# A change to a kernel

A Trainium2 kernel in raw Bass. Each change is traced through the code before it is run; then its result is given, and at the end why.

## The inputs

From the reference program:

~~~python
kernel_name = 'mk_adj_ffn_d1_adj_r2_d910b6'
~~~

The reference program's inputs, by name, type and shape:

~~~text
x: float32 [64, 128, 128]
adj: float32 [64, 128, 128]
L0_gnn_Wv: float32 [128, 128]
L0_gnn_bv: float32 [128]
L0_gnn_Wk: float32 [128, 128]
L0_gnn_bk: float32 [128]
L0_gnn_Wq: float32 [128, 128]
L0_gnn_bq: float32 [128]
L0_gnn_Wo: float32 [128, 128]
L0_gnn_bo: float32 [128]
L0_ffn_Wr: float32 [128, 8]
L0_ffn_br: float32 [8]
L0_ffn_W1: float32 [8, 128, 256]
L0_ffn_b1: float32 [8, 256]
L0_ffn_W2: float32 [8, 256, 128]
L0_ffn_b2: float32 [8, 128]
L0_ffn_gamma: float32 [128]
L0_ffn_beta: float32 [128]
~~~

## The kernel

This version passes the check below. Parts that the changes do not touch are left out, as marked.

~~~python
from contextlib import ExitStack
import concourse.bass as bass
from concourse import mybir
F32 = mybir.dt.float32
I32 = mybir.dt.int32
U32 = mybir.dt.uint32
ALU = mybir.AluOpType
ACT = mybir.ActivationFunctionType
AX = mybir.AxisListType
P = 128
G = 4
TOP = 2
NEG = 9000000000000000.0
LN_EPS = 1e-5
RSQRT_MAGIC = float(0x5F3759DF)
NEWTONS = 3
CHAIN1 = 4
CHAIN2 = 4 + 3 * NEWTONS
CAPACITY_FACTOR = 1.25
# ... lines 20 to 25 stand in the diff
def run_steps(engine, body, first, loop_from, loop_to, end):
    for s in range(first, loop_from):
        body(0, s)
    with engine.Fori(loop_from // 2, loop_to // 2) as i:
        body(i, 0)
        body(i, 1)
    for s in range(loop_to, end):
        body(0, s)
def build(nc, x, adj, Wv, bv, Wk, bk, Wq, bq, Wo, bo, Wr, br, W1, b1, W2, b2, gamma, beta, out):
    GRAPHS, NODES, D = x.shape
    E, _, FF = W1.shape
    FC = FF // P
    GROUPS = GRAPHS // G
    GD = G * D
    W1C = FF + FC
    CAPACITY = float(-(-GRAPHS * NODES * CAPACITY_FACTOR // E))
    assert NODES == P and D == P and FF % P == 0 and GRAPHS % (2 * G) == 0
    def live(g):
        return not isinstance(g, int) or 0 <= g < GROUPS
# ... lines 45 to 50 left out
    with ctx:
# ... lines 52 to 55 left out
        def sem(name):
            return ctx.enter_context(nc.semaphore(name))
        x_res = sb("x_res", [P, GRAPHS * D])
        xl_res = sb("xl_res", [P, GRAPHS * D])
        xlT_res = sb("xlT_res", [P, GRAPHS * P])
# ... lines 61 to 67 left out
        gamma_bc = sb("gamma_bc", [P, D])
        beta_bc = sb("beta_bc", [P, D])
# ... lines 70 to 74 left out
        ident = sb("ident", [P, P])
        ones = sb("ones", [P, W1C])
# ... lines 77 to 83 left out
        neg_mask = sb("neg_mask", [P, GD])
        score = sb("score", [P, GD])
# ... lines 86 to 88 left out
        xl = sb("xl", [P, 2, GD])
# ... lines 90 to 92 left out
        mean_sum = sb("mean_sum", [P, GRAPHS])
        stats = sb("stats", [P, 2, 2 * G, 6])
        mv = sb("mv", [P, 2, 2 * G, 2])
        neg_mean = sb("neg_mean", [P, 2, 2 * G])
        rstd = sb("rstd", [P, 2, 2 * G])
# ... lines 98 to 104 left out
        rt = sb("rt", [GRAPHS, 16, E])
        r1 = sb("r1", [GRAPHS, 16])
        top_at = sb("top_at", [GRAPHS, E], U32)
        picked = sb("picked", [GRAPHS, 2 * TOP])
        picked_diag = sb("picked_diag", [GRAPHS, 2 * TOP, GRAPHS])
        w_bc = sb("w_bc", [P, TOP, GRAPHS])
        w1_at = sb("w1_at", [1, GRAPHS * TOP], I32)
        w2_at = sb("w2_at", [1, GRAPHS * TOP], I32)
# ... lines 113 to 117 left out
        neg_mr = sb("neg_mr", [P, G])
        b_p, b_t, b_s, b_y, b_q, b_k, b_v, b_w = (bank("bank_" + n) for n in "ptsyqkvw")
        h_banks, y_banks = (b_q, b_k, b_p, b_y), (b_v, b_w, b_s, b_t)
        x_in = [sem(f"x_in{n}") for n in range(2)]
        adj_in = [sem(f"adj_in{n}") for n in range(2)]
        qkv_w_in, wo_in, rows_in, late_w_in, w1_in, w2_in = (
            sem(n) for n in ("qkv_w_in", "wo_in", "rows_in", "late_w_in", "w1_in", "w2_in"))
        zeroed, ident_ready, const_ready = sem("zeroed"), sem("ident_ready"), sem("const_ready")
        cols_in_psum, cols_ready = sem("cols_in_psum"), sem("cols_ready")
        stats1_done, stats2_done = sem("stats1_done"), sem("stats2_done")
        centred = [sem("xn_centred"), sem("xl_centred")]
        ln_chain, log_ready, guess_ready, ln_ready = (
            sem("ln_chain"), sem("log_ready"), sem("guess_ready"), sem("ln_ready"))
        xn_ready, xnT_in_psum, xnT_ready = sem("xn_ready"), sem("xnT_in_psum"), sem("xnT_ready")
        q_in_psum, k_in_psum, v_in_psum = sem("q_in_psum"), sem("k_in_psum"), sem("v_in_psum")
        q_ready, k_ready, v_ready = sem("q_ready"), sem("k_ready"), sem("v_ready")
        vw_in_psum, vw_ready = sem("vw_in_psum"), sem("vw_ready")
        scores_in_psum, scores_masked = sem("scores_in_psum"), sem("scores_masked")
        neg_mask_ready, score_ready, max_ready = (
            sem("neg_mask_ready"), sem("score_ready"), sem("max_ready"))
        prob_ready, probT_in_psum, probT_ready = (
            sem("prob_ready"), sem("probT_in_psum"), sem("probT_ready"))
        rden_ready, y_in_psum, rel_ready, x1_ready = (
# ... lines 141 to 146 stand in the diff
        bias2_ready, bias2_out = sem("bias2_ready"), sem("bias2_out")
        bias2_in = [sem(f"bias2_in{n}") for n in range(2)]
        w1_picked, h_in_psum, gelu_done, e_in_psum = (
            sem("w1_picked"), sem("h_in_psum"), sem("gelu_done"), sem("e_in_psum"))
        res_ready = sem("group_res_ready")
        z0_done, z_done, zstats_done = sem("z0_done"), sem("z_done"), sem("zstats_done")
        ln2_chain, ln2_ready, unit_ready = (
# ... lines 154 to 159 stand in the diff
            return tensor[:, bass.ds(b * D, D)]
        def places(engine, table, first, graphs, stride):
            at = table[0:1, bass.ds(first * TOP, graphs * TOP)]
            _, values = nc.values_load_multi_w_load_instructions(
                at, engines=[engine], min_val=0, max_val=(E - 1) * stride,
                skip_runtime_bounds_check_because="top-2 of E experts")
            return values
        def by_graph(ap):
            return ap.rearrange("p (g n) -> p g n", g=G)
        def repeat(ap, times):
            return ap.unsqueeze(1).broadcast_to([ap.shape[0], times, ap.shape[1]])
        block = ctx.enter_context(nc.Block())
        @block.sync
        def _(sp):
            x_v = x.rearrange("b n d -> n b d")
            adj_v = adj.rearrange("b n m -> n b m")
            def load_x(i):
                for n in range(2):
                    wait(sp, x_in[n], 16 * i)
                    after(sp, x_in[n], i, 16)
                    sp.dma_start(by_graph(group(x_res, 2 * i + n)),
                                 x_v[:, bass.ds((2 * i + n) * G, G), :]).then_inc(x_in[n], 16)
            def load_adj(i):
                for n in range(2):
                    g = 2 * i + n
                    wait(sp, adj_in[n], 16 * i)
                    wait(sp, neg_mask_ready, g - 1)
                    wait(sp, scores_masked, g - 1)
                    after(sp, adj_in[n], i, 16)
                    sp.dma_start(by_graph(adj_sb[:, n, :]),
                                 adj_v[:, bass.ds(g * G, G), :]).then_inc(adj_in[n], 16)
# ... lines 191 to 193 left out
            sp.dma_start(wo_sb[:, :], Wo).then_inc(wo_in, 16)
            sp.dma_start(bo_bc[:, :], bo.unsqueeze(0).broadcast_to([P, D])).then_inc(wo_in, 16)
            load_x(2)
            load_adj(1)
            sp.dma_start(wr_sb[:, :], Wr).then_inc(late_w_in, 16)
            sp.dma_start(br_bc[:, :], br.unsqueeze(0).broadcast_to([GRAPHS, E])).then_inc(late_w_in, 16)
            sp.dma_start(b2_sb[:, :], b2).then_inc(late_w_in, 16)
            for dst, src in ((gamma_bc, gamma), (beta_bc, beta)):
                sp.dma_start(dst[:, :], src.unsqueeze(0).broadcast_to([P, D])).then_inc(late_w_in, 16)
# ... lines 203 to 206 left out
            sp.dma_start(w1v[:, :, 0:FF], W1.rearrange("e d f -> d e f")).then_inc(w1_in, 16)
            sp.dma_start(w2_sb[:, :].rearrange("p (e c d) -> p e c d", e=E, c=FC),
                         W2.rearrange("e (c p) d -> p e c d", p=P)).then_inc(w2_in, 16)
            sp.wait_ge(bias2_ready, 1)
            sp.dma_start(bias2_dram, bias2[:, :]).then_inc(bias2_out, 16)
            sp.wait_ge(bias2_out, 16)
            bias2_v = bias2_dram.rearrange("(g b) d -> g (b d)", b=G)
            def load_bias2(i):
                for n in range(2):
                    wait(sp, bias2_in[n], 16 * i)
                    after(sp, bias2_in[n], i, 16)
                    sp.dma_start(group(b2bc, 2 * i + n), bias2_v[bass.ds(2 * i + n, 1), :]
                                 .broadcast_to([P, GD])).then_inc(bias2_in[n], 16)
            load_bias2(0)
            with sp.Fori(1, GROUPS // 2) as i:
                load_bias2(i)
            out_v = out.rearrange("b n d -> n b d")
            def store(g):
                sp.wait_ge(final_ready, g + 1)
# ... lines 226 to 234 stand in the diff
            nc.gpsimd.memset(ones[:, :], 1.0).then_inc(const_ready, 1)
            nc.gpsimd.iota(iota_e[:, :], pattern=[[1, E]], base=0, channel_multiplier=0,
                           allow_small_or_imprecise_dtypes=True).then_inc(const_ready, 1)
            pool.wait_ge(zeroed, 1)
            nc.gpsimd.affine_select(out=ident[:, :], in_=ident[:, :], compare_op=ALU.not_equal,
                                    fill=1.0, base=0, pattern=[[-1, P]],
                                    channel_multiplier=1).then_inc(ident_ready, 1)
            for dst, src in ((wq_sb, Wq), (wk_sb, Wk), (wv_sb, Wv)):
                pool.dma_start(dst[:, :], src).then_inc(qkv_w_in, 16)
            def normalise(dst, g, par, ln, ready):
                def each(ap):
                    return ap[:, par, ln * G:(ln + 1) * G].unsqueeze(2).broadcast_to([P, G, D])
                nc.gpsimd.tensor_tensor(by_graph(dst), by_graph(group(x_res, g)), each(neg_mean),
                                        ALU.add).then_inc(centred[ln], 1)
                wait(pool, centred[ln], g + 1)
                nc.gpsimd.tensor_tensor(by_graph(dst), by_graph(dst), each(rstd),
                                        ALU.mult).then_inc(ready, 1)
            def step(i, c):
                s = 2 * i + c
                g = s + 1
                if live(g):
                    wait(pool, ln_ready, g + 1)
# ... lines 257 to 263 stand in the diff
                                            ALU.add).then_inc(score_ready, 1)
                if live(s):
# ... lines 266 to 272 stand in the diff
                    normalise(xl[:, (c + 1) % 2, :], g, c % 2, 1, xl_ready)
                g = s
                if live(g):
                    nc.gpsimd.tensor_scalar(neg_mask[:, :], adj_sb[:, c % 2, :], -1.0, NEG,
                                            ALU.add, ALU.mult).then_inc(neg_mask_ready, 1)
            run_steps(pool, step, -1, 6, 14, GROUPS + 3)
            pool.wait_ge(experts_ready, 1)
            pool.wait_ge(w1_in, 16)
            pool.wait_ge(cols_ready, 2)
            def pick(g, j, at):
                b = g * G + j
                wait(pool, gelu_done, b - G + 1)
                for k in range(TOP):
                    last = nc.gpsimd.tensor_tensor(w1_pick[:, j, k, :],
                                                   w1_sb[:, bass.ds(at[j * TOP + k], W1C)],
                                                   ones[:, :], ALU.mult)
                last.then_inc(w1_picked, 1)
            def residual(i, c):
# ... lines 291 to 293 left out
                nc.gpsimd.tensor_tensor(group(xl_res, g), group(xl_res, g), group(b2bc, g),
                                        ALU.add).then_inc(res_ready, 1)
            def group_step(i, c):
                at = places(mybir.EngineType.Pool, w1_at, (2 * i + c) * G, G, W1C)
                for j in range(G):
                    pick(2 * i + c, j, at)
                if isinstance(i, int) and i == c == 0:
                    for n in range(2):
# ... lines 302 to 307 stand in the diff
            for n, src in enumerate((bq, bk, bv)):
                act.dma_start(bias_rows[n:n + 1, :], src.unsqueeze(0)).then_inc(rows_in, 16)
            act.dma_start(bias_rows[3:NROWS, :],
                          b1.rearrange("e (c p) -> (e c) p", p=P)).then_inc(rows_in, 16)
            def relu_of(dst, src, n, ready):
                nc.scalar.activation(dst[:, :], src[:, :], ACT.Relu,
                                     bias=bias_cols[:, n:n + 1]).then_inc(ready, 1)
            def step(i, c):
                s = 2 * i + c
                g = s
                if live(g):
                    act.wait_ge(xnT_in_psum, g + 1)
                    wait(act, v_in_psum, g)
                    nc.scalar.activation(xnT[:, :], b_t[:, :], ACT.Copy).then_inc(xnT_ready, 1)
                g = s - 2
                if live(g):
# ... lines 324 to 326 left out
                if chained(s):
                    lo, hi = ln_columns(s)
                    act.wait_ge(ln_chain, CHAIN1 * (s + 2) + 2)
                    wait(act, ln_ready, s + 2)
                    nc.scalar.activation(log_var[:, lo:hi], var_eps[:, lo:hi],
                                         ACT.Ln).then_inc(log_ready, 1)
                    act.wait_ge(log_ready, s + 3)
                    nc.scalar.activation(rough[:, lo:hi], log_var[:, lo:hi], ACT.Exp,
                                         scale=-0.5).then_inc(guess_ready, 1)
                g = s - 4
                if live(g):
# ... lines 338 to 344 stand in the diff
                if live(g):
                    act.wait_ge(q_in_psum, g + 1)
                    if isinstance(g, int) and g == 0:
                        act.wait_ge(cols_ready, 1)
                    wait(act, scores_in_psum, g)
                    relu_of(qT, b_q, 0, q_ready)
                g = s - 2
                if live(g):
# ... lines 353 to 355 left out
                    for j in range(G):
                        last = nc.scalar.activation(rel[:, j * D:(j + 1) * D],
                                                    b_y[:, j * D:(j + 1) * D], ACT.Relu,
                                                    scale=rden[:, c % 2, j:j + 1])
# ... lines 360 to 368 left out
                if live(g):
# ... lines 370 to 372 left out
                    for j in range(G):
                        last = nc.scalar.activation(
                            prob[:, j * P:(j + 1) * P], score[:, j * P:(j + 1) * P], ACT.Exp,
                            bias=neg_max[:, (c + 1) % 2, j:j + 1],
                            accum_out=den[:, (c + 1) % 2, j:j + 1])
                    last.then_inc(prob_ready, 1)
            run_steps(act, step, -2, 6, 12, GROUPS + 4)
# ... lines 380 to 390 stand in the diff
                act.wait_ge(h_in_psum, b + 1)
                wait(act, e_in_psum, b - G + 1)
                for k in range(TOP):
                    for f in range(FC):
                        at = (k * FC + f) * P
                        last = nc.scalar.activation(
# ... lines 397 to 409 stand in the diff
                    if gelus:
                        gelu(g, j)
                    if units and j >= 2:
                        unit(g - 2, 2 * j - 4)
                        unit(g - 2, 2 * j - 3)
            group_step(0, True, False)
            group_step(1, True, False)
# ... lines 417 to 423 stand in the diff
                v, t, y = var_eps[:, lo:hi], newton_t[:, lo:hi], newton_y[:, lo:hi]
                dve.wait_ge(chain, base + n + 1)
                if n == 0:
                    op = nc.vector.tensor_scalar(halved[:, lo:hi], v.bitcast(I32), 1, None,
                                                 ALU.logical_shift_right)
                elif n == 1:
                    op = nc.vector.tensor_scalar(guess[:, lo:hi], halved[:, lo:hi], -1.0,
                                                 RSQRT_MAGIC, ALU.mult, ALU.add)
                else:
                    r, m = divmod(n - 2, 3)
                    prev = guess[:, lo:hi].bitcast(F32) if r == 0 else y
                    if m == 0:
                        op = nc.vector.tensor_tensor(t, prev, prev, ALU.mult)
                    elif m == 1:
                        op = nc.vector.scalar_tensor_tensor(t, t, -0.5, v, ALU.mult, ALU.mult)
# ... lines 439 to 443 left out
            def bias_columns():
                dve.wait_ge(cols_in_psum, 1)
                nc.vector.tensor_copy(bias_cols[:, :], b_t[:, 0:3]).then_inc(cols_ready, 1)
# ... lines 447 to 449 left out
            def step(i, c):
                s = 2 * i + c
                par, odd = c % 2, (c + 1) % 2
# ... lines 453 to 459 left out
                lo, hi = ln_columns(s)
                def refine(n):
# ... lines 462 to 464 left out
                    if n == 0:
                        dve.wait_ge(guess_ready, s + 3)
                        nc.vector.tensor_tensor(t, y, y, ALU.mult).then_inc(ln_chain, 1)
                    elif n == 1:
                        dve.wait_ge(ln_chain, CHAIN1 * (s + 2) + 3)
                        nc.vector.scalar_tensor_tensor(t, t, -0.5, v, ALU.mult,
                                                       ALU.mult).then_inc(ln_chain, 1)
                    else:
                        dve.wait_ge(ln_chain, CHAIN1 * (s + 2) + 4)
                        nc.vector.scalar_tensor_tensor(rstd[:, par, lo:hi], t, 1.5, y, ALU.add,
                                                       ALU.mult).then_inc(ln_ready, 1)
# ... lines 476 to 480 left out
                if chained(s):
                    wait(dve, xl_ready, s - 4)
                if live(s + 3):
                    dve.wait_ge(x_in[odd], 16 * (i + (c + 3) // 2 + 1))
                g = s - 2
                if live(g):
                    wait(dve, rel_ready, g - 1)
                    dve.wait_ge(prob_ready, g + 1)
                    nc.vector.reciprocal(rden[:, par, :], den[:, par, :]).then_inc(rden_ready, 1)
# ... lines 490 to 494 left out
                if chained(s):
                    dve.wait_ge(ln_chain, CHAIN1 * (s + 2) + 1)
                    nc.vector.tensor_scalar(var_eps[:, lo:hi], mv[:, par, lo:hi, 1], LN_EPS, None,
                                            ALU.add).then_inc(ln_chain, 1)
                    nc.vector.tensor_scalar(neg_mean[:, par, lo:hi], mv[:, par, lo:hi, 0], -1.0,
                                            None, ALU.mult)
                if isinstance(s, int) and s == -1:
                    bias_columns()
                g = s - 1
                if live(g):
                    wait(dve, y_in_psum, g - 1)
                    if isinstance(g, int) and g == 0:
                        dve.wait_ge(wo_in, 16 * 2)
                    dve.wait_ge(vw_in_psum, g + 1)
                    nc.vector.tensor_tensor(by_graph(vw[:, odd, :]), by_graph(b_w[:, :]),
                                            repeat(bo_bc[:, :], G), ALU.add).then_inc(vw_ready, 1)
                x_stats((1,))
                if live(g):
                    dve.wait_ge(adj_in[odd], 16 * (i + (c - 1) // 2 + 1))
                    wait(dve, prob_ready, g)
# ... lines 515 to 528 stand in the diff
                if live(g):
                    dve.wait_ge(rel_ready, g + 1)
# ... lines 531 to 553 stand in the diff
            dve.wait_ge(route_pe, 1)
            dve.wait_ge(late_w_in, 16 * 5)
            then(vec.scalar_tensor_tensor(rt[:, 0, :], b_s[0:GRAPHS, 0:E], 1.0 / NODES,
                                          br_bc[:, :], ALU.mult, ALU.add))
            then(vec.tensor_reduce(columns(0), rt[:, 0, :], AX.X, ALU.max, negate=True))
            dve.wait_ge(route_act, 1)
# ... lines 560 to 601 stand in the diff
                b = g * G + j
                by = y_banks[j]
                at = k * D
                if k == 0:
                    dve.wait_ge(e_in_psum, b + 1)
                    if j == 0:
# ... lines 608 to 610 left out
                vec.scalar_tensor_tensor(graph(xl_res, b), by[:, at:at + D],
                                         w_bc[:, k, bass.ds(b, 1)], graph(xl_res, b),
                                         ALU.mult, ALU.add).then_inc((z0_done, z_done)[k], 1)
            def z_stats(b, j):
                vec.bn_stats(stats[:, 0, j, :], graph(xl_res, b)).then_inc(zstats_done, 1)
# ... lines 616 to 619 left out
            def chain_op(g, n):
                base = CHAIN2 * g
                if n < 0:
                    dve.wait_ge(ln2_chain, base + 1)
                    vec.tensor_scalar(var_eps[:, 0:G], mv[:, 0, 0:G, 1], LN_EPS, None,
                                      ALU.add).then_inc(ln2_chain, 1)
                elif n < RSQRT_OPS:
                    if n == RSQRT_OPS - 1:
                        wait(dve, unit_ready, g)
                    rsqrt_op(n, ln2_chain, base + 1, 0, G, rstd[:, 0, 0:G], ln2_chain)
                else:
                    dve.wait_ge(ln2_chain, base + RSQRT_OPS + 2)
                    vec.scalar_tensor_tensor(neg_mr[:, :], mv[:, 0, 0:G, 0], -1.0, rstd[:, 0, 0:G],
                                             ALU.mult, ALU.mult).then_inc(ln2_ready, 1)
            def final(g, part):
                u, x1 = by_graph(group(xl_res, g)), by_graph(group(x_res, g))
                if part == 0:
                    dve.wait_ge(unit_ready, g + 1)
                    vec.tensor_tensor(u, u, repeat(gamma_bc[:, :], G), ALU.mult).then_inc(scaled, 1)
                elif part == 1:
                    vec.tensor_tensor(x1, x1, repeat(beta_bc[:, :], G), ALU.add).then_inc(shifted, 1)
                else:
                    dve.wait_ge(scaled, g + 1)
                    dve.wait_ge(shifted, g + 1)
                    vec.tensor_tensor(x1, x1, u, ALU.add).then_inc(final_ready, 1)
            def group_step(g, zs, chain, finals):
                if chain:
                    dve.wait_ge(zstats_done, g * G)
                n = -1
                for j in range(G):
                    if zs:
                        z_of(g, j, 0)
                    if chain and j == 0:
                        aggregate(g - 1)
                    if zs and j > 0:
                        dve.wait_ge(z_done, g * G + j)
                    if chain:
                        chain_op(g - 1, n)
                    if zs and j > 0:
                        z_stats(g * G + j - 1, j - 1)
                    if chain:
                        chain_op(g - 1, n + 1)
                    if zs:
                        z_of(g, j, 1)
                    if chain and n + 2 < RSQRT_OPS + 1:
                        chain_op(g - 1, n + 2)
                    n += 3
                    if finals and j in (1, 2):
                        final(g - 3, j - 1)
                if chain:
                    for n in range(n, RSQRT_OPS + 1):
                        chain_op(g - 1, n)
                if zs:
                    dve.wait_ge(z_done, g * G + G)
                if finals:
                    final(g - 3, 2)
                if zs:
                    z_stats(g * G + G - 1, G - 1)
# ... lines 678 to 688 stand in the diff
            pe.wait_ge(rows_in, 16 * 4)
            nc.tensor.transpose(b_t[:, 0:NROWS], bias_rows[:, :],
                                ident[0:NROWS, 0:NROWS]).then_inc(cols_in_psum, 1)
            pe.wait_ge(cols_ready, 2)
            pe.wait_ge(qkv_w_in, 16 * 3)
            def transposes(dst, src, done):
                for j in range(G):
                    op = nc.tensor.transpose(dst[:, j * P:(j + 1) * P], src[:, j * P:(j + 1) * P],
                                             ident[:, :])
                op.then_inc(done, 1)
            def products(dst, left, right, done):
                for j in range(G):
                    cut = slice(j * P, (j + 1) * P)
                    op = nc.tensor.matmul(dst[:, cut], left[:, cut],
                                          right[:, cut] if right.shape[-1] == GD else right,
                                          start=True, stop=True)
                op.then_inc(done, 1)
            def step(i, c):
                s = 2 * i + c
                g = s
                if live(g):
                    pe.wait_ge(xn_ready, g + 1)
                    wait(pe, xlT_ready, g - 4)
                    transposes(b_t, xn[:, c % 2, :], xnT_in_psum)
                g = s - 1
                if live(g):
                    pe.wait_ge(q_ready, g + 1)
                    pe.wait_ge(k_ready, g + 1)
                    wait(pe, scores_masked, g)
                    products(b_s, qT, kT, scores_in_psum)
                    if isinstance(g, int) and g == 0:
                        pe.wait_ge(wo_in, 16 * 2)
                    pe.wait_ge(v_ready, g + 1)
                    wait(pe, vw_ready, g)
                    products(b_w, vT, wo_sb[:, :], vw_in_psum)
                g = s - 2
                if live(g):
                    pe.wait_ge(prob_ready, g + 1)
# ... lines 727 to 734 stand in the diff
                        wait(pe, xlT_ready, g)
                    transposes(b_t, xl[:, c % 2, :], xlT_in_psum)
                def project(w, dst, done, free):
                    if live(s):
                        pe.wait_ge(xnT_ready, s + 1)
                        wait(pe, free, s)
                        nc.tensor.matmul(dst[:, :], w[:, :], xnT[:, :], start=True,
# ... lines 742 to 744 left out
                if live(g):
# ... lines 746 to 751 left out
            run_steps(pe, step, 0, 6, 16, GROUPS + 4)
            pe.wait_ge(mean_done, GROUPS)
            pe.wait_ge(late_w_in, 16 * 5)
            pe.wait_ge(const_ready, 2)
            nc.tensor.matmul(b_s[0:GRAPHS, 0:E], mean_sum[:, :], wr_sb[:, :], start=True,
                             stop=True).then_inc(route_pe, 1)
# ... lines 758 to 776 stand in the diff
                pe.wait_ge(w1_picked, b + 1)
                wait(pe, gelu_done, b - G + 1)
                for k in range(TOP):
                    for f in range(FC):
                        at = (k * FC + f) * P
                        op = nc.tensor.matmul(h_banks[j][:, at:at + P],
                                              w1_pick[:, j, k, f * P:(f + 1) * P],
                                              graph(xlT_res, b), start=True, stop=True)
                op.then_inc(h_in_psum, 1)
            def experts(b, j, at):
                pe.wait_ge(gelu_done, b + 1)
                wait(pe, z_done, b - G + 1)
                for k in range(TOP):
                    for f in range(FC):
                        op = nc.tensor.matmul(y_banks[j][:, k * D:(k + 1) * D],
                                              hT[:, j, (k * FC + f) * P:(k * FC + f + 1) * P],
                                              w2_sb[:, bass.ds(at[k] + f * D, D)],
                                              start=(f == 0), stop=(f == FC - 1))
                op.then_inc(e_in_psum, 1)
            LAG = 2
            def group_step(g, lagging):
# ... lines 798 to 803 stand in the diff
                        experts(g * G + j - LAG, (j - LAG) % G, at[n:n + TOP])
            group_step(0, False)
            group_step(1, True)
            with pe.Fori(2, GROUPS) as g:
                group_step(g, True)
            at = places(mybir.EngineType.PE, w2_at, GRAPHS - LAG, LAG, FC * D)
            for n in range(LAG):
                experts(GRAPHS - LAG + n, G - LAG + n, at[n * TOP:(n + 1) * TOP])
# ... lines 812 to 829 left out
~~~

## The check

Each version is built for the chip and then run in the instruction-level simulator with its race detector on. The run must end, and the outputs must be finite and agree with the reference within bounds. A version can fail by a data race, a semaphore race, a deadlock, NaN or inf, wrong values, a read of memory that it has not written, or a refusal by the build. The simulator fills memory that was never written with NaN and refuses most reads of bytes that still belong to an earlier tile.

## Change 1, to the kernel above

~~~diff
--- before.py
+++ after.py
@@ -20,6 +20,8 @@
 def wait(engine, semaphore, value):
     if not isinstance(value, int) or value > 0:
         engine.wait_ge(semaphore, value)
+def is_last(i, n):
+    return isinstance(i, int) and i == n - 1
 def after(engine, semaphore, i, value=1):
     if not isinstance(i, int):
         engine.wait_ge(semaphore, value)
@@ -141,6 +143,8 @@
             sem("rden_ready"), sem("y_in_psum"), sem("rel_ready"), sem("x1_ready"))
         xl_ready, xlT_in_psum, xlT_ready, mean_done = (
             sem("xl_ready"), sem("xlT_in_psum"), sem("xlT_ready"), sem("mean_done"))
+        last_score_ready, last_xl_ready = sem("last_score_ready"), sem("last_xl_ready")
+        mean_in_psum = sem("mean_in_psum")
         xl_saved = [sem(f"xl_saved{n}") for n in range(2)]
         route_pe, route_dve, route_act = sem("route_pe"), sem("route_dve"), sem("route_act")
         experts_ready = sem("experts_ready")
@@ -154,6 +158,9 @@
             sem("ln2_chain"), sem("group_ln2_ready"), sem("group_unit_ready"))
         scaled, shifted, final_ready, out_done = (
             sem("group_scaled"), sem("group_shifted"), sem("group_final_ready"), sem("out_done"))
+        late_scaled, late_shifted, late_final_ready = (
+            sem("late_scaled"), sem("late_shifted"), sem("late_final_ready"))
+        last_unit = sem("last_unit")
         def group(tensor, g):
             return tensor[:, bass.ds(g * GD, GD)]
         def graph(tensor, b):
@@ -226,9 +233,20 @@
                 after(sp, final_ready, g)
                 sp.dma_start(out_v[:, bass.ds(g * G, G), :],
                              by_graph(group(x_res, g))).then_inc(out_done, 16)
-            with sp.Fori(0, GROUPS) as g:
+            with sp.Fori(0, GROUPS - 4) as g:
                 store(g)
-            sp.wait_ge(out_done, 16 * GROUPS)
+            for n in range(3):
+                g = GROUPS - 4 + n
+                sp.wait_ge(late_final_ready, n + 1)
+                sp.dma_start(out_v[:, g * G:(g + 1) * G, :],
+                             by_graph(group(x_res, g))).then_inc(out_done, 16)
+            for n in range(2):
+                lo = GRAPHS - G + n * G // 2
+                sp.wait_ge(final_ready, GROUPS - 4 + n + 1)
+                sp.dma_start(out_v[:, lo:lo + G // 2, :],
+                             x_res[:, lo * D:(lo + G // 2) * D]
+                             .rearrange("p (g n) -> p g n", g=G // 2)).then_inc(out_done, 16)
+            sp.wait_ge(out_done, 16 * (GROUPS + 1))
         @block.gpsimd
         def _(pool):
             nc.gpsimd.memset(ident[:, :], 0.0).then_inc(zeroed, 1)
@@ -257,7 +275,7 @@
                     wait(pool, xnT_in_psum, g - 1)
                     normalise(xn[:, (c + 1) % 2, :], g, (c + 1) % 2, 0, xn_ready)
                 g = s - 1
-                if live(g):
+                if live(g) and not is_last(g, GROUPS):
                     wait(pool, scores_masked, g + 1)
                     wait(pool, neg_mask_ready, g + 1)
                     nc.gpsimd.tensor_tensor(score[:, :], score[:, :], neg_mask[:, :],
@@ -266,7 +284,7 @@
                     pool.wait_ge(adj_in[c % 2], 16 * (i + c // 2 + 1))
                     wait(pool, score_ready, s)
                 g = s - 3
-                if live(g):
+                if live(g) and not is_last(g, GROUPS):
                     wait(pool, ln_ready, g + 6)
                     wait(pool, xlT_in_psum, g - 1)
                     wait(pool, xl_saved[(c + 1) % 2], 16 * (i + (c - 3) // 2))
@@ -302,6 +320,28 @@
                         pool.wait_ge(xl_saved[n], 16 * (GROUPS // 2))
                 residual(i, c)
             run_steps(pool, group_step, 0, 2, GROUPS, GROUPS)
+            def scale(g):
+                pool.wait_ge(unit_ready, g + 1)
+                nc.gpsimd.tensor_tensor(by_graph(group(xl_res, g)), by_graph(group(xl_res, g)),
+                                        repeat(gamma_bc[:, :], G), ALU.mult).then_inc(late_scaled, 1)
+            def shift(g):
+                nc.gpsimd.tensor_tensor(by_graph(group(x_res, g)), by_graph(group(x_res, g)),
+                                        repeat(beta_bc[:, :], G), ALU.add).then_inc(late_shifted, 1)
+            def add(g, n):
+                pool.wait_ge(late_scaled, n)
+                if n < 3:
+                    pool.wait_ge(late_shifted, n)
+                else:
+                    pool.wait_ge(shifted, GROUPS - 4 + 1)
+                nc.gpsimd.tensor_tensor(group(x_res, g), group(x_res, g), group(xl_res, g),
+                                        ALU.add).then_inc(late_final_ready, 1)
+            for n in (1, 2):
+                shift(GROUPS - 5 + n)
+                scale(GROUPS - 5 + n)
+                add(GROUPS - 5 + n, n)
+            shift(GROUPS - 1)
+            scale(GROUPS - 2)
+            add(GROUPS - 2, 3)
         @block.scalar
         def _(act):
             nc.scalar.preload_act_table_set("natural_log_exp_and_others")
@@ -338,7 +378,10 @@
                     act.wait_ge(xlT_in_psum, g + 1)
                     nc.scalar.activation(group(xlT_res, g), b_t[:, :],
                                          ACT.Copy).then_inc(xlT_ready, 1)
-                    act.wait_ge(xl_ready, g + 1)
+                    if is_last(g, GROUPS):
+                        act.wait_ge(last_xl_ready, 1)
+                    else:
+                        act.wait_ge(xl_ready, g + 1)
                     act.dma_start(group(xl_res, g),
                                   xl[:, c % 2, :]).then_inc(xl_saved[c % 2], 16)
                 g = s
@@ -380,11 +423,12 @@
             act.wait_ge(route_dve, 2)
             nc.scalar.activation(rt[:, 1, :], rt[:, 0, :], ACT.Exp, bias=r1[:, 0:1],
                                  accum_out=r1[:, 1:2]).then_inc(route_act, 1)
-            act.wait_ge(route_dve, 9)
+            act.wait_ge(route_dve, 8)
             nc.scalar.activation(rt[:, 5, :], rt[:, 4, :], ACT.Exp, bias=r1[:, 3:4],
                                  accum_out=r1[:, 4:5]).then_inc(route_act, 1)
-            act.wait_ge(route_dve, 14)
-            nc.scalar.activation(r1[:, 7:8], r1[:, 6:7], ACT.Exp).then_inc(route_act, 1)
+            act.wait_ge(route_dve, 12)
+            nc.scalar.activation(r1[:, 7:8], r1[:, 6:7], ACT.Exp,
+                                 scale=r1[:, 5:6]).then_inc(route_act, 1)
             nc.scalar.preload_act_table(ACT.Gelu)
             def gelu(g, j):
                 b = g * G + j
@@ -397,13 +441,13 @@
                             hT[:, j, at:at + P], h_banks[j][:, at:at + P], ACT.Gelu,
                             bias=w1_pick[:, j, k, FF + f:FF + f + 1])
                 last.then_inc(gelu_done, 1)
-            def unit(g, j):
+            def unit(g, j, end=G - 1):
                 if j == 0:
                     wait(act, ln2_ready, g + 1)
                 last = nc.scalar.activation(graph(xl_res, g * G + j), graph(xl_res, g * G + j),
                                             ACT.Identity, scale=rstd[:, 0, j:j + 1],
                                             bias=neg_mr[:, j:j + 1])
-                if j == G - 1:
+                if j == end:
                     last.then_inc(unit_ready, 1)
             def group_step(g, gelus, units):
                 for j in range(G):
@@ -417,7 +461,8 @@
             with act.Fori(2, GROUPS) as g:
                 group_step(g, True, True)
             group_step(GROUPS, False, True)
-            group_step(GROUPS + 1, False, True)
+            for j in range(G // 2):
+                unit(GROUPS - 1, j, G // 2 - 1)
         @block.vector
         def _(dve):
             def rsqrt_op(n, chain, base, lo, hi, dst, ready):
@@ -515,14 +560,34 @@
                     dve.wait_ge(scores_in_psum, g + 1)
                     nc.vector.tensor_tensor(score[:, :], b_s[:, :], adj_sb[:, odd, :],
                                             ALU.mult).then_inc(scores_masked, 1)
+                if is_last(g, GROUPS):
+                    dve.wait_ge(scores_masked, g + 1)
+                    dve.wait_ge(neg_mask_ready, g + 1)
+                    nc.vector.tensor_tensor(score[:, :], score[:, :], neg_mask[:, :],
+                                            ALU.add).then_inc(last_score_ready, 1)
                 x_stats((2,))
                 refine(0)
                 x_stats((3,))
                 refine(1)
                 refine(2)
+                if is_last(s - 3, GROUPS):
+                    g = s - 3
+                    dve.wait_ge(ln_ready, s + 3)
+                    dve.wait_ge(xlT_in_psum, g - 1)
+                    dve.wait_ge(xl_saved[odd], 16 * (g // 2))
+                    for j in range(G):
+                        op = nc.vector.tensor_scalar(
+                            xl[:, odd, j * D:(j + 1) * D], graph(x_res, g * G + j),
+                            neg_mean[:, par, G + j:G + j + 1], rstd[:, par, G + j:G + j + 1],
+                            ALU.add, ALU.mult)
+                    op.then_inc(last_xl_ready, 1)
+                    g = s - 1
                 if live(g):
                     wait(dve, prob_ready, g - 1)
-                    dve.wait_ge(score_ready, g + 1)
+                    if is_last(g, GROUPS):
+                        dve.wait_ge(last_score_ready, 1)
+                    else:
+                        dve.wait_ge(score_ready, g + 1)
                     nc.vector.tensor_reduce(neg_max[:, odd, :], by_graph(score[:, :]), AX.X,
                                             ALU.max, negate=True).then_inc(max_ready, 1)
                 g = s - 2
@@ -531,23 +596,33 @@
                     nc.vector.tensor_tensor(group(x_res, g), group(x_res, g), rel[:, :],
                                             ALU.add).then_inc(x1_ready, 1)
                     dve.wait_ge(x1_ready, g + 1)
-                g = s - 5
-                if live(g):
-                    dve.wait_ge(xlT_ready, g + 1)
-                    nc.vector.tensor_reduce(mean_sum[:, bass.ds(g * G, G)],
-                                            by_graph(group(xlT_res, g)),
-                                            AX.X, ALU.add).then_inc(mean_done, 1)
+                def mean_sums(g):
+                    if is_last(g, GROUPS):
+                        dve.wait_ge(mean_in_psum, 1)
+                        nc.vector.tensor_copy(mean_sum[:, g * G:], b_w[:, 0:G]
+                                              ).then_inc(mean_done, 1)
+                    elif live(g):
+                        dve.wait_ge(xlT_ready, g + 1)
+                        nc.vector.tensor_reduce(mean_sum[:, bass.ds(g * G, G)],
+                                                by_graph(group(xlT_res, g)),
+                                                AX.X, ALU.add).then_inc(mean_done, 1)
+                draining = isinstance(s, int) and s >= GROUPS
+                if not draining:
+                    mean_sums(s - 5)
                 g = s - 2
                 if live(g):
                     for j in range(G):
                         op = nc.vector.bn_stats(stats[:, odd, G + j, :], graph(x_res, g * G + j))
                     op.then_inc(stats2_done, 1)
+                if draining:
+                    mean_sums(s - 5)
             run_steps(dve, step, -3, 6, 12, GROUPS + 5)
             count = [0]
-            def then(op):
+            def then(op, needed=True):
                 count[0] += 1
                 op.then_inc(route_dve, 1)
-                dve.wait_ge(route_dve, count[0])
+                if needed:
+                    dve.wait_ge(route_dve, count[0])
             def columns(n):
                 return r1[:, n:n + 1]
             vec = nc.vector
@@ -560,42 +635,45 @@
             then(vec.reciprocal(columns(2), columns(1)))
             then(vec.tensor_scalar(rt[:, 2, :], rt[:, 1, :], columns(2), None, ALU.mult))
             dve.wait_ge(route_pe, 2)
-            then(vec.tensor_scalar(rt[:, 3, :], b_s[0:GRAPHS, E:2 * E], float(NODES), None, ALU.mult))
-            then(vec.reciprocal(rt[:, 6, :], rt[:, 3, :]))
-            then(vec.tensor_scalar(rt[:, 7, :], rt[:, 6, :], CAPACITY, 1.0, ALU.mult, ALU.min))
+            then(vec.reciprocal(rt[:, 6, :], b_s[0:GRAPHS, E:2 * E]))
+            then(vec.tensor_scalar(rt[:, 7, :], rt[:, 6, :], CAPACITY / NODES, 1.0, ALU.mult,
+                                   ALU.min))
             then(vec.tensor_tensor(rt[:, 4, :], rt[:, 2, :], rt[:, 7, :], ALU.mult))
             then(vec.tensor_reduce(columns(3), rt[:, 4, :], AX.X, ALU.max, negate=True))
             dve.wait_ge(route_act, 2)
-            then(vec.reciprocal(columns(5), columns(4)))
-            then(vec.tensor_scalar(rt[:, 8, :], rt[:, 5, :], columns(5), None, ALU.mult))
-            then(vec.max(rt[:, 9, :], rt[:, 8, :]))
-            then(vec.max_index(top_at[:, :], rt[:, 9, :], rt[:, 8, :]))
+            then(vec.max(rt[:, 9, :], rt[:, 5, :]))
+            then(vec.max_index(top_at[:, :], rt[:, 9, :], rt[:, 5, :]), False)
+            then(vec.reciprocal(columns(5), columns(4)), False)
             then(vec.tensor_tensor(columns(6), rt[:, 9, 1:2], rt[:, 9, 0:1], ALU.subtract))
             then(vec.tensor_copy(picked[:, TOP:2 * TOP], top_at[:, 0:TOP]))
+            dve.wait_ge(const_ready, 2)
+            dve.wait_ge(ident_ready, 1)
+            def diagonal(lo):
+                return vec.tensor_tensor(
+                    picked_diag[:, lo:lo + TOP, :], repeat(ident[0:GRAPHS, 0:GRAPHS], TOP),
+                    picked[:, lo:lo + TOP].unsqueeze(2).broadcast_to([GRAPHS, TOP, GRAPHS]),
+                    ALU.mult)
+            then(diagonal(TOP), False)
             dve.wait_ge(route_act, 3)
             then(vec.tensor_scalar(columns(8), columns(7), 1.0, None, ALU.add))
             then(vec.reciprocal(picked[:, 0:1], columns(8)))
+            dve.wait_ge(route_pe, 3)
+            for table, stride in ((w1_at, W1C), (w2_at, FC * D)):
+                vec.tensor_scalar(table[:, :].rearrange("p (b k) -> p b k", k=TOP),
+                                  b_w[0:1, 0:TOP * GRAPHS].rearrange("p (k b) -> p b k", k=TOP),
+                                  float(stride), None, ALU.mult).then_inc(experts_ready, 1)
             then(vec.tensor_tensor(picked[:, 1:2], picked[:, 0:1], columns(7), ALU.mult))
-            dve.wait_ge(const_ready, 2)
-            dve.wait_ge(ident_ready, 1)
-            then(vec.tensor_tensor(picked_diag[:, :, :], repeat(ident[0:GRAPHS, 0:GRAPHS], 2 * TOP),
-                                   picked[:, :].unsqueeze(2).broadcast_to([GRAPHS, 2 * TOP, GRAPHS]),
-                                   ALU.mult))
+            then(diagonal(0), False)
             for k in range(TOP):
                 then(vec.tensor_scalar(rt[:, 10 + k, :], iota_e[:, :], picked[:, TOP + k:TOP + k + 1],
                                        picked[:, k:k + 1], ALU.is_equal, ALU.mult))
-            then(vec.tensor_tensor(rt[:, 12, :], rt[:, 10, :], rt[:, 11, :], ALU.add))
-            dve.wait_ge(route_pe, 3)
-            for table, stride in ((w1_at, W1C), (w2_at, FC * D)):
-                vec.tensor_scalar(table[:, :].rearrange("p (b k) -> p b k", k=TOP),
-                                  b_t[0:1, TOP * GRAPHS:2 * TOP * GRAPHS]
-                                  .rearrange("p (k b) -> p b k", k=TOP), float(stride), None,
-                                  ALU.mult).then_inc(experts_ready, 1)
+            then(vec.tensor_tensor(rt[:, 12, :], rt[:, 10, :], rt[:, 11, :], ALU.add), False)
+            dve.wait_ge(route_pe, 4)
             vec.tensor_copy(w_bc[:, :, :], b_t[:, 0:TOP * GRAPHS]
                             .rearrange("p (k b) -> p k b", k=TOP)).then_inc(experts_ready, 1)
-            dve.wait_ge(route_pe, 4)
+            dve.wait_ge(route_pe, 5)
             vec.tensor_copy(denseT[:, :], b_s[0:E, 0:GRAPHS]).then_inc(route_dve, 1)
-            dve.wait_ge(route_pe, 5)
+            dve.wait_ge(route_pe, 6)
             vec.tensor_copy(bias2[:, :], b_y[0:GRAPHS, 0:D]).then_inc(bias2_ready, 1)
             dve.wait_ge(experts_ready, 3)
             def z_of(g, j, k):
@@ -678,11 +756,30 @@
             group_step(0, True, False, False)
             group_step(1, True, True, False)
             group_step(2, True, True, False)
-            with dve.Fori(3, GROUPS) as g:
+            with dve.Fori(3, GROUPS - 1) as g:
                 group_step(g, True, True, True)
-            group_step(GROUPS, False, True, True)
-            group_step(GROUPS + 1, False, False, True)
-            group_step(GROUPS + 2, False, False, True)
+            g = GROUPS - 1
+            group_step(g, True, True, False)
+            final(g - 1, 1)
+            group_step(GROUPS, False, True, False)
+            dve.wait_ge(ln2_ready, GROUPS)
+            for j in range(G // 2, G):
+                op = vec.tensor_scalar(graph(xl_res, g * G + j), graph(xl_res, g * G + j),
+                                       rstd[:, 0, j:j + 1], neg_mr[:, j:j + 1], ALU.mult, ALU.add)
+            op.then_inc(last_unit, 1)
+            for n in range(2):
+                cut = slice((g * G + n * G // 2) * D, (g * G + (n + 1) * G // 2) * D)
+                u = xl_res[:, cut].rearrange("p (g n) -> p g n", g=G // 2)
+                if n == 0:
+                    dve.wait_ge(unit_ready, GROUPS)
+                else:
+                    dve.wait_ge(last_unit, 1)
+                vec.tensor_tensor(u, u, repeat(gamma_bc[:, :], G // 2), ALU.mult
+                                  ).then_inc(scaled, 1)
+                dve.wait_ge(scaled, GROUPS - 4 + n + 1)
+                dve.wait_ge(late_shifted, 3)
+                vec.tensor_tensor(x_res[:, cut], x_res[:, cut], xl_res[:, cut], ALU.add
+                                  ).then_inc(final_ready, 1)
         @block.tensor
         def _(pe):
             pe.wait_ge(ident_ready, 1)
@@ -727,8 +824,15 @@
                     wait(pe, probT_ready, g)
                     transposes(b_p, prob, probT_in_psum)
                 g = s - 4
-                if live(g):
-                    pe.wait_ge(xl_ready, g + 1)
+                if is_last(g, GROUPS):
+                    pe.wait_ge(last_xl_ready, 1)
+                    for j in range(G):
+                        op = nc.tensor.matmul(b_w[:, j:j + 1], xl[:, c % 2, j * D:(j + 1) * D],
+                                              ones[:, 0:1], start=True, stop=True)
+                    op.then_inc(mean_in_psum, 1)
+                if live(g):
+                    if not is_last(g, GROUPS):
+                        pe.wait_ge(xl_ready, g + 1)
                     if live(s):
                         wait(pe, xnT_ready, s + 1)
                     else:
@@ -758,19 +862,21 @@
             pe.wait_ge(route_dve, 4)
             nc.tensor.matmul(b_s[0:GRAPHS, E:2 * E], ones[0:GRAPHS, 0:GRAPHS], rt[:, 2, :],
                              start=True, stop=True).then_inc(route_pe, 1)
-            pe.wait_ge(route_dve, 19)
-            nc.tensor.matmul(b_t[:, 0:2 * TOP * GRAPHS], ones[0:GRAPHS, 0:P],
-                             picked_diag[:, :, :].rearrange("b q c -> b (q c)"), start=True,
-                             stop=True).then_inc(route_pe, 1)
-            pe.wait_ge(route_dve, 22)
+            def spread(dst, lo, step):
+                pe.wait_ge(route_dve, step)
+                nc.tensor.matmul(dst[:, 0:TOP * GRAPHS], ones[0:GRAPHS, 0:P],
+                                 picked_diag[:, lo:lo + TOP, :].rearrange("b q c -> b (q c)"),
+                                 start=True, stop=True).then_inc(route_pe, 1)
+            spread(b_w, TOP, 14)
+            spread(b_t, 0, 18)
+            pe.wait_ge(route_dve, 21)
             nc.tensor.transpose(b_s[0:E, 0:GRAPHS], rt[:, 12, :],
                                 ident[0:GRAPHS, 0:GRAPHS]).then_inc(route_pe, 1)
-            pe.wait_ge(route_dve, 23)
+            pe.wait_ge(route_dve, 22)
             nc.tensor.matmul(b_y[0:GRAPHS, 0:D], denseT[:, :], b2_sb[:, :], start=True,
                              stop=True).then_inc(route_pe, 1)
             pe.wait_ge(w2_in, 16)
-            pe.wait_ge(experts_ready, 3)
-            pe.wait_ge(bias2_ready, 1)
+            pe.wait_ge(experts_ready, 2)
             pe.wait_ge(xlT_ready, GROUPS)
             def hidden(g, j):
                 b = g * G + j
@@ -798,6 +904,9 @@
                 first = 0 if lagging else LAG
                 at = places(mybir.EngineType.PE, w2_at, g * G + first - LAG, G - first, FC * D)
                 for j in range(G):
+                    if not lagging and j == G - 1:
+                        pe.wait_ge(experts_ready, 3)
+                        pe.wait_ge(bias2_ready, 1)
                     hidden(g, j)
                     if j >= first:
                         n = TOP * (j - first)
~~~

### Trace

1. Hunks in order.
   - `is_last` helper: true only for an int equal to n-1.
   - New semaphores: `last_score_ready`, `last_xl_ready`, `mean_in_psum`, `late_scaled`, `late_shifted`, `late_final_ready`, `last_unit`.
   - SP stores: loop to GROUPS-4, three stores on `late_final_ready`, two half-group stores, `out_done` total 16*(GROUPS+1).
   - Pool: skips the last score add and last LN2 normalise; gains late shift/scale/add.
   - ACT: `last_xl_ready` wait, route waits 8 and 12, `scale=r1[:,5:6]`, half of the last `unit`.
   - DVE: last score add, last `xl`, `mean_sums`, shorter routing, new tail.
   - PE: mean matmuls into `b_w`, `spread` into `b_w` and `b_t`, renumbered waits, moved `experts_ready`/`bias2_ready` waits.

2. Sizes. PE's loop runs to step 15, so GROUPS is at least 16; 16 (GRAPHS 64) is used below. In static steps `body(0, s)` gives i=0, c=s.

3. Last score, group 15, DVE s=16. Who writes `neg_mask`? Pool s=15, after `wait(pool, score_ready, s)` = 15, which group 14's add reaches earlier in that step. DVE waits `scores_masked` 16 and `neg_mask_ready` 16, adds, increments `last_score_ready`, and the reduce waits for it. Pool's `score_ready` ends at 15; its wait for s=16 sits under `live(16)`, which is false. Nothing is left waiting for a sixteenth.

4. Last `xl`, DVE s=18: par=0, odd=1. Pool would have used `xl[:, (18+1)%2]` = slot 1 and statistics parity 0, which agree. `ln_ready` is 21 on both sides, and DVE's own `refine(2)` just before supplies it; `neg_mean` was issued earlier on DVE. Slot 1 last held group 13: `xlT_in_psum` 14 covers PE's read, and `xl_saved[1]` 16*7=112 covers saves 1,3,...,13. x_res group 15 is final after the `x1_ready` wait in step 17. (x+neg_mean)*rstd is the same value.

5. Could DVE s=18 deadlock on the save of group 13? ACT issues it at s=17 before `rel` of group 15, and DVE s=17 already waited `rel_ready` 16. PE's and ACT's earlier step-17 work is thus issued without needing DVE s=18. `wait(dve, xl_ready, s - 4)` at s=18 asks 14 of 15 available. `chained` is left out; its columns serve LN1 group s+2 or LN2 group s-3, so s=18 appears to be its last step.

6. ACT s=19 waits `last_xl_ready` and then DMAs slot 1, so `xl_saved[1]` reaches 128, what Pool's first group step expects (16*(GROUPS//2)).

7. Mean, PE s=19: `b_w[:, j:j+1]` = xl.T @ ones, the sum over nodes per feature, equal to the reduction of xlT. Is `b_w` free? DVE read it for vw of group 15 at s=16, before the instruction that increments `last_xl_ready`. Are `ones` written? Pool's memset precedes the affine_select behind `ident_ready`, which PE waited for; each Q7 core finishes its share of one instruction before starting the next, so that completion includes the memset. Four `start=True` matmuls share a bank, but none accumulates later, so clearing bits is harmless (the Trainium skill's PSUM page says bits are cleared, not data). DVE s=20 waits `mean_in_psum`, and the range ends at GROUPS+5=21, so it runs. `mean_done` totals 16.

8. `mean_done` no longer implies the last `xlT_ready`. Can `spread(b_t, 0, 18)` overwrite `b_t` under ACT's last copy? `route_dve` 18 needs `route_act` 3, incremented by an ACT instruction issued after that copy. The skill's PSUM page says the ScalarE queue is strict FIFO. PE also waits `xlT_ready` GROUPS before `hidden` reads xlT_res.

9. Route counts. 1 rt0, 2 max, 3 reciprocal, 4 rt2 (PE waits 4), 5 rt6, 6 rt7, 7 rt4, 8 col3 (ACT waits 8), 9 max, 10 index, 11 col5, 12 col6 (ACT waits 12, both r1 operands ready), 13 picked copy, 14 diagonal(TOP) (PE 14), 15 col8, 16 picked0, 17 picked1, 18 diagonal(0) (PE 18), 19 and 20 rt10/11, 21 rt12 (PE 21), 22 denseT (PE 22). Every unwaited step's result is read only after its own or a later count: index 10 is read by 13 after waiting 12; `diagonal(0)` touches other columns than `diagonal(TOP)`.

10. `route_pe`: 1, 2, spread b_w 3, spread b_t 4, transpose 5, bias 6. DVE waits 3 before the tables, 4 before w_bc, 5 before denseT, 6 before bias2. PE's wait for 14 can be met before `route_act` 3, so `route_pe` 3 has no cycle.

11. Values: CAPACITY/NODES over the sum equals the old form. Maximum over unnormalised exponentials keeps the order, and (e2-e1)/sum, the argument of the exponential, equals the old difference of probabilities. The scale operand is a [P,1] fp32 column, which ACTIVATE takes. The reciprocal reads a single PSUM input, legal on VectorE.

12. PE enters the experts with `experts_ready` 2: w2_at is written and both reads of `b_w` done. Group 0 writes b_q, b_k, b_p, then experts(0) b_v. Is `b_y` (bias2), `b_s` (denseT) or `b_t` (w_bc) touched too soon? At j=3 the waits `experts_ready` 3 and `bias2_ready` stand before `hidden(0, 3)` writes b_y; b_s and b_t follow in group 1. Pool's wait of 1 covers w1_at.

13. DVE tail. The loop 3..14 finals groups 0..11: `final_ready`, `scaled`, `shifted` = 12. `final(14, 1)` makes `shifted` 13, which Pool's `add(14, 3)` asks. Pool: shift 12, 13, 15 gives `late_shifted` 1, 2, 3; scale 12, 13, 14 waits `unit_ready` 13, 14, 15. At n=3 the late_shifted value is for group 15, but the branch uses `shifted` instead. Group 12..14 stores wait 1, 2, 3.

14. Are gamma/beta visible to Pool, which never names `late_w_in` in printed lines? It waited `experts_ready`, issued by DVE after `late_w_in` 80; x_res's additions are behind it too.

15. Group 15: ACT units j=0,1 give `unit_ready` 16; DVE does j=2,3 after `ln2_ready` 16, disjoint. The overwrite of rstd waited `unit_ready` 15, reached by ACT's group_step(16), units of group 14. Bn_stats reads finished by `zstats_done` 64. Halves: scaled 13, 14; `late_shifted` 3 before the add; `final_ready` 13, 14 match SP. Pool issues shift(15) before waiting `unit_ready` 15, so no cycle. `out_done` gets 12+3+2=17 increments of 16, the awaited sum.

16. Left-out lines (`residual`, `aggregate`, `chained`) are unchanged and no fault follows from printed ones. Each new semaphore has one incrementing engine. The riskiest new access is the mean matmul into `b_w` with slot 1 of `xl`; `pe.wait_ge(last_xl_ready, 1)` closes both. The forecast is a pass, the remaining doubt being the transitive order on `b_t` and the unseen lines.

Verdict before the run: it passes the check (chance of passing: 88 in 100).

### Result

The version passed the check.

## Why change 1 passed

A near version failed with a semaphore race:

~~~text
SemaphoreRace: DVE (I-2292) increments semaphore 146:xl_ready from 15 to 16 and is not ordered after PE (I-3165)'s wait for it >= 15, which can be met by Pool (I-461) (incremented it to 15) and also by this update: on hardware the wait may pass after either.
~~~

From that version to this one (the hunks that bear on the fault; one other is left out):

~~~diff
--- before.py
+++ after.py
@@ -144,4 +144,5 @@
         xl_ready, xlT_in_psum, xlT_ready, mean_done = (
             sem("xl_ready"), sem("xlT_in_psum"), sem("xlT_ready"), sem("mean_done"))
+        last_score_ready, last_xl_ready = sem("last_score_ready"), sem("last_xl_ready")
         mean_in_psum = sem("mean_in_psum")
         xl_saved = [sem(f"xl_saved{n}") for n in range(2)]
@@ -378,5 +379,8 @@
                     nc.scalar.activation(group(xlT_res, g), b_t[:, :],
                                          ACT.Copy).then_inc(xlT_ready, 1)
-                    act.wait_ge(xl_ready, g + 1)
+                    if is_last(g, GROUPS):
+                        act.wait_ge(last_xl_ready, 1)
+                    else:
+                        act.wait_ge(xl_ready, g + 1)
                     act.dma_start(group(xl_res, g),
                                   xl[:, c % 2, :]).then_inc(xl_saved[c % 2], 16)
@@ -577,9 +581,12 @@
                             neg_mean[:, par, G + j:G + j + 1], rstd[:, par, G + j:G + j + 1],
                             ALU.add, ALU.mult)
-                    op.then_inc(xl_ready, 1)
+                    op.then_inc(last_xl_ready, 1)
                     g = s - 1
                 if live(g):
                     wait(dve, prob_ready, g - 1)
-                    dve.wait_ge(score_ready, g + 1)
+                    if is_last(g, GROUPS):
+                        dve.wait_ge(last_score_ready, 1)
+                    else:
+                        dve.wait_ge(score_ready, g + 1)
                     nc.vector.tensor_reduce(neg_max[:, odd, :], by_graph(score[:, :]), AX.X,
                                             ALU.max, negate=True).then_inc(max_ready, 1)
@@ -819,5 +826,5 @@
                 g = s - 4
                 if is_last(g, GROUPS):
-                    pe.wait_ge(xl_ready, g + 1)
+                    pe.wait_ge(last_xl_ready, 1)
                     for j in range(G):
                         op = nc.tensor.matmul(b_w[:, j:j + 1], xl[:, c % 2, j * D:(j + 1) * D],
@@ -825,5 +832,6 @@
                     op.then_inc(mean_in_psum, 1)
                 if live(g):
-                    pe.wait_ge(xl_ready, g + 1)
+                    if not is_last(g, GROUPS):
+                        pe.wait_ge(xl_ready, g + 1)
                     if live(s):
                         wait(pe, xnT_ready, s + 1)
~~~

The place most easily broken is the handover of the last `xl` group from Pool to DVE. With GROUPS 16 (the message's counts agree), Pool raises `xl_ready` to 15 for group 14 and DVE writes group 15.

In the near version DVE raised the same semaphore: `op.then_inc(xl_ready, 1)`. PE's wait for group 14 is `xl_ready` >= 15. DVE's printed waits before its write are `ln_ready` 21, `xlT_in_psum` 14 and `xl_saved[1]` 112. At s=18 `wait(dve, xl_ready, s - 4)` asks at most 14. None follows PE's wait for 15, and none requires Pool's fifteenth increment. So DVE's update could also meet that wait, possibly before Pool has written group 14; that reading of slot 0 is likely, not run.

The rule behind the message: an increment that could also meet a wait must be ordered after that wait or after the increments that the wait counted.

Here `op.then_inc(last_xl_ready, 1)` moves DVE's signal to its own semaphore. PE and ACT wait for `last_xl_ready` 1 for the last group, and `if not is_last(g, GROUPS)` removes PE's old wait for 16, which nothing would meet. `xl_ready` is then raised by Pool alone.

The trace in hindsight. The forecast was right. Step 16 touched the deciding point with "Each new semaphore has one incrementing engine", and steps 4 to 7 gave the `last_xl_ready` order on ACT and PE. The trace never asked what a shared `xl_ready` would allow; step 5 came near with "asks 14 of 15 available". Recounted: 112 for `xl_saved[1]`, `route_dve` up to 22, `route_pe` up to 6, and 12+3+2=17 stores. Step 5 rested partly on the left-out `chained`, and step 16 left `residual` and `aggregate` unseen. The pass settles for the simulator the doubt about the order on `b_t`, not for the chip.

To carry over. When the last item of a counted stream moves to another engine, check whether its increment of the old semaphore could meet an earlier wait while ordered neither after that wait nor after the increments that the wait counted. With a separate semaphore, check that every waiter for the last item was moved to it.
